# Token-shift mix rewritten as previous plus mu times difference: subtraction moved to GpSimd, and the Scalar, Vector and GpSimd schedules of the value stage and the last block re-timed

A Trainium2 kernel in raw Bass, reviewed for correctness before it was run.

## The reference

~~~python
import numpy as np
import jax
import jax.numpy as jnp
def _softmax(x, axis=-1):
    return jax.nn.softmax(x, axis=axis)
def _gelu(x):
    return jax.nn.gelu(x, approximate=True)
def _silu(x):
    return jax.nn.silu(x)
def _sigmoid(x):
    return jax.nn.sigmoid(x)
def _layernorm(x, axis=-1, eps=1e-05):
    m = jnp.mean(x, axis=axis, keepdims=True)
    v = jnp.var(x, axis=axis, keepdims=True)
    return (x - m) / jnp.sqrt(v + eps)
def _scatter_add(tgt, idx, src, axis=0):
    return tgt.at[idx].add(src)
def _segment_sum(src, seg, n):
    return jax.ops.segment_sum(src, seg, n)
kernel_name = 'mk_sandwich_d1_jaxref_r4_ea11cb'
def setup_inputs(seed: int=0):
    np.random.seed(seed)
    _w = jnp.asarray
    def _L0_attn_setup():
        import jax, jax.numpy as jnp
        import numpy as np
        D = 256
        K_LOW1 = D // 4
        K_LOW2 = D // 4
        def mix_precision_matmul(x, w):
            d = x.shape[-1]
            w1 = w[:K_LOW1]
            wh = w[K_LOW1:d - K_LOW2]
            w2 = w[d - K_LOW2:]
            y1 = jnp.matmul(x[..., :K_LOW1].astype(jnp.float16), w1.astype(jnp.float16)).astype(jnp.float32)
            yh = jnp.matmul(x[..., K_LOW1:d - K_LOW2], wh)
            y2 = jnp.matmul(x[..., d - K_LOW2:].astype(jnp.float16), w2.astype(jnp.float16)).astype(jnp.float32)
            return y1 + yh + y2
        key = jax.random.key(seed)
        k1, k2, k3, k4 = jax.random.split(key, 4)
        B, N, d = (8, 512, D)
        x = jax.random.normal(k1, (B, N, d), dtype=jnp.float32)
        weight_qkv = jax.random.normal(k2, (d, 3 * d), dtype=jnp.float32) * d ** (-0.5)
        out_w = jax.random.normal(k3, (d, d), dtype=jnp.float32) * d ** (-0.5)
        out_b = jax.random.normal(k4, (d,), dtype=jnp.float32) * 0.01
        return {'x': x, 'weight_qkv': weight_qkv, 'out_w': out_w, 'out_b': out_b}
    _L0_attn_in = _L0_attn_setup()
    def _L0_ffn_setup():
        import jax, jax.numpy as jnp
        import numpy as np
        DIM = 256
        def _reference_tuple_inner(x, W_r, W_k, W_v, mu_r, mu_k):
            B, T, C = x.shape
            x_prev = jnp.concatenate([jnp.zeros((B, 1, C), x.dtype), x[:, :-1, :]], axis=1)
            xr = mu_r * x + (1.0 - mu_r) * x_prev
            xk = mu_k * x + (1.0 - mu_k) * x_prev
            r = jax.nn.sigmoid(jnp.einsum('btc,dc->btd', xr, W_r))
            k = jnp.einsum('btc,dc->btd', xk, W_k)
            k_act = jnp.square(jax.nn.relu(k))
            out = r * jnp.einsum('btc,dc->btd', k_act, W_v)
            new_state = x[:, -1, :]
            return (out, new_state)
        key = jax.random.key(seed)
        ks = jax.random.split(key, 6)
        B, T, C = (8, 512, DIM)
        x = jax.random.normal(ks[0], (B, T, C), dtype=jnp.float32)
        s = 1.0 / np.sqrt(C)
        W_r = jax.random.uniform(ks[1], (C, C), jnp.float32, -s, s)
        W_k = jax.random.uniform(ks[2], (C, C), jnp.float32, -s, s)
        W_v = jax.random.uniform(ks[3], (C, C), jnp.float32, -s, s)
        mu_r = jax.random.uniform(ks[4], (C,), jnp.float32)
        mu_k = jax.random.uniform(ks[5], (C,), jnp.float32)
        return {'x': x, 'W_r': W_r, 'W_k': W_k, 'W_v': W_v, 'mu_r': mu_r, 'mu_k': mu_k}
    _L0_ffn_in = _L0_ffn_setup()
    _d = {'L0_attn_x': _L0_attn_in['x'], 'L0_attn_weight_qkv': _L0_attn_in['weight_qkv'], 'L0_attn_out_w': _L0_attn_in['out_w'], 'L0_attn_out_b': _L0_attn_in['out_b'], 'L0_ffn_W_r': _L0_ffn_in['W_r'], 'L0_ffn_W_k': _L0_ffn_in['W_k'], 'L0_ffn_W_v': _L0_ffn_in['W_v'], 'L0_ffn_mu_r': _L0_ffn_in['mu_r'], 'L0_ffn_mu_k': _L0_ffn_in['mu_k']}
    _x0 = _d['L0_attn_x']
    _d['L0_attn_x'] = jax.random.normal(jax.random.fold_in(jax.random.key(seed), 1), (4, 2048, 256), dtype=_x0.dtype)
    del _x0
    return _d
def reference(L0_attn_x, L0_attn_weight_qkv, L0_attn_out_w, L0_attn_out_b, L0_ffn_W_r, L0_ffn_W_k, L0_ffn_W_v, L0_ffn_mu_r, L0_ffn_mu_k):
    def _L0_attn_ref(x, weight_qkv, out_w, out_b):
        import jax, jax.numpy as jnp
        import numpy as np
        D = 256
        K_LOW1 = D // 4
        K_LOW2 = D // 4
        def mix_precision_matmul(x, w):
            d = x.shape[-1]
            w1 = w[:K_LOW1]
            wh = w[K_LOW1:d - K_LOW2]
            w2 = w[d - K_LOW2:]
            y1 = jnp.matmul(x[..., :K_LOW1].astype(jnp.float16), w1.astype(jnp.float16)).astype(jnp.float32)
            yh = jnp.matmul(x[..., K_LOW1:d - K_LOW2], wh)
            y2 = jnp.matmul(x[..., d - K_LOW2:].astype(jnp.float16), w2.astype(jnp.float16)).astype(jnp.float32)
            return y1 + yh + y2
        d = x.shape[-1]
        qkv = mix_precision_matmul(x, weight_qkv)
        q, k, v = jnp.split(qkv, 3, axis=-1)
        q = q / jnp.sqrt(jnp.asarray(d, dtype=q.dtype))
        qk = jnp.einsum('bqd,bkd->bqk', q, k)
        s = jax.nn.softmax(qk, axis=-1)
        y = jnp.einsum('bqk,bkd->bqd', s, v)
        return jnp.matmul(y, out_w.T) + out_b
    def _L0_ffn_ref(x, W_r, W_k, W_v, mu_r, mu_k):
        import jax, jax.numpy as jnp
        import numpy as np
        DIM = 256
        def _reference_tuple_inner(x, W_r, W_k, W_v, mu_r, mu_k):
            B, T, C = x.shape
            x_prev = jnp.concatenate([jnp.zeros((B, 1, C), x.dtype), x[:, :-1, :]], axis=1)
            xr = mu_r * x + (1.0 - mu_r) * x_prev
            xk = mu_k * x + (1.0 - mu_k) * x_prev
            r = jax.nn.sigmoid(jnp.einsum('btc,dc->btd', xr, W_r))
            k = jnp.einsum('btc,dc->btd', xk, W_k)
            k_act = jnp.square(jax.nn.relu(k))
            out = r * jnp.einsum('btc,dc->btd', k_act, W_v)
            new_state = x[:, -1, :]
            return (out, new_state)
        return _reference_tuple_inner(x, W_r, W_k, W_v, mu_r, mu_k)[0]
    x = L0_attn_x
    x = x + _layernorm(_L0_attn_ref(_layernorm(x, axis=-1), L0_attn_weight_qkv, L0_attn_out_w, L0_attn_out_b), axis=-1)
    x = x + _layernorm(_L0_ffn_ref(_layernorm(x, axis=-1), L0_ffn_W_r, L0_ffn_W_k, L0_ffn_W_v, L0_ffn_mu_r, L0_ffn_mu_k), axis=-1)
    return x
_drawn_inputs = setup_inputs
def setup_inputs(seed=0):
    import zlib
    import numpy as np
    out = dict(_drawn_inputs(seed))
    spreads = {}
    factors = {}
    for name, (base, spread) in spreads.items():
        noise = np.random.default_rng([zlib.crc32(name.encode()), seed]).standard_normal(out[name].shape)
        drawn = base * np.exp(spread * noise) if base else spread * noise
        out[name] = jnp.asarray(drawn.astype(out[name].dtype))
    for name, factor in factors.items():
        out[name] = (out[name] * factor).astype(out[name].dtype)
    return out
~~~

## The kernel before

This version passed the check below.

Parts that the change does not touch are left out, as marked.

~~~python
from contextlib import ExitStack
import concourse.bass as bass
from concourse import mybir
F32 = mybir.dt.float32
F32R = mybir.dt.float32r
F16 = mybir.dt.float16
ALU = mybir.AluOpType
ACT = mybir.ActivationFunctionType
P = 128
BLK = 512
EPS = 1e-5
def sandwich(nc, x, w_qkv, out_w, out_b, w_r, w_k, w_v, mu_r, mu_k, out):
    NB, N, D = x.shape
    LOW = D // 4
    HALVES = D // P
    NJ = N // BLK
    NT = BLK // P
    NC = N // BLK
    NKT = N // P
    UNITS = NT * NC
    SCALE = float(D) ** -0.5
    RING = 4
    AHEAD = 3
    XPER = 2
# ... lines 25 to 28 left out
    with ctx:
        def sb(name, shape, dt=F32):
            return ctx.enter_context(nc.sbuf_tensor(name, shape, dt))
        def sem(name):
            return ctx.enter_context(nc.semaphore(name))
        def bank(name):
            return ctx.enter_context(nc.psum_tensor(name, [P, BLK], F32))
        ident = sb("ident", [P, P])
        QK, OUT, KEY, REC, VAL = range(5)
        wt_hi = sb("wt_hi", [P, 5, HALVES, D], F32R)
        wt_lo = sb("wt_lo", [P, 5, HALVES, D], F32R)
        w_half = sb("w_half", [P, 3 * D], F16)
        bias_row = sb("bias_row", [P, D])
        mu = sb("mu", [P, 2, HALVES])
        one_minus_mu = sb("one_minus_mu", [P, 2, HALVES])
        minus_half = sb("minus_half", [P, NT])
        eps = sb("eps", [P, NT])
        zeros = sb("zeros", [P, NT])
        xin = sb("xin", [P, NJ, NT, D])
        x_half = sb("x_half", [P, NT, P], F16)
        xt_low = sb("xt_low", [P, N], F32R)
# ... lines 50 to 92 left out
        S = [bank(f"S{i}") for i in range(4)]
        T = S[2:] + S[:2]
        Y = [bank(f"Y{i}") for i in range(HALVES)]
        M = [bank(f"M{i}") for i in range(2)]
        def f32(ap):
            return ap.bitcast(F32)
        def pair(ap):
            return ap.rearrange("p (t d) -> p t d", t=2)
        qkv_in = sem("qkv_in"); w_in = sem("w_in"); vec_in = sem("vec_in"); mu_made = sem("mu_made")
        ident_zero = sem("ident_zero"); ident_made = sem("ident_made"); consts_made = sem("consts_made")
        w_half_made = sem("w_half_made"); w_rounded = sem("w_rounded"); w_turned = sem("w_turned")
        w_copied = sem("w_copied"); w_multiplied = sem("w_multiplied")
        w_hi_made = sem("w_hi_made"); w_lo_made = sem("w_lo_made")
        x_in = [sem(f"x_in{i}") for i in range(NJ)]
        pre_stats = sem("pre_stats"); pre_moments = sem("pre_moments"); pre_eps = sem("pre_eps")
# ... lines 108 to 115 left out
        sum_made = sem("sum_made"); inv_made = sem("inv_made"); o_done = sem("o_done"); att_made = sem("att_made")
        res_in = sem("res_in"); stored = sem("stored")
        stats = sem("stats"); moments = sem("moments"); eps_added = sem("eps_added"); mean_turned = sem("mean_turned")
        rstd_made = sem("rstd_made"); shift_made = sem("shift_made")
        att_normed = sem("att_normed"); res_made = sem("res_made"); mix_in_made = sem("mix_in_made")
        mix_in_turned = sem("mix_in_turned"); xt_made = sem("xt_made"); carried = sem("carried")
        prev_part = sem("prev_part"); mixed_made = sem("mixed_made"); xm_hi_made = sem("xm_hi_made")
        xm_lo_made = sem("xm_lo_made")
        key_done = sem("key_done"); relu_made = sem("relu_made"); sq_made = sem("sq_made"); sq_hi_made = sem("sq_hi_made")
        sq_lo_made = sem("sq_lo_made")
        rec_done = sem("rec_done"); rec_exp = sem("rec_exp"); rec_plus = sem("rec_plus"); rec_made = sem("rec_made")
        val_done = sem("val_done"); gated_made = sem("gated_made")
        g_stats = sem("g_stats"); g_moments = sem("g_moments"); g_eps_added = sem("g_eps_added")
# ... lines 129 to 131 left out
        EXPS = NT + 1
        stage_qkv = [probs[:, 0, h * 3 * D:(h + 1) * 3 * D] for h in range(HALVES)]
        stage_w = probs[:, 1, :].rearrange("p (w h c) -> p w h c", w=4, h=HALVES)
        STAGED = (out_w, w_k, w_r, w_v)
        turned_w = probs[:, 2, :].rearrange("p (w h c) -> p w h c", w=4, h=HALVES)
        W_BANKS = S + M + Y[:1]
        QK_BANK, OUT_BANK = Y[1], S[2]
        last = NB * NJ - 1
        PT = NT // 2
        last_res = probs[:, 2, 0:NT * D].rearrange("p (t d) -> p t d", t=NT)
        last_rec = probs[:, 3, 0:2 * BLK].rearrange("p (i c) -> p i c", i=2)
        def half_tiles(a):
            return range(a * PT, (a + 1) * PT)
        def half_cols(a):
            return slice(a * PT * P, (a + 1) * PT * P)
        block = ctx.enter_context(nc.Block())
        @block.sync
        def _(sp):
# ... lines 150 to 154 left out
            def block_io(g, at, following):
# ... lines 156 to 158 left out
                sp.dma_start(ob[at], gate[:, :, :]).then_inc(stored, 16)
            sp.dma_start(stage_qkv[0][0:LOW, :], w_qkv[D - LOW:D, :]).then_inc(qkv_in, 16)
            sp.dma_start(stage_qkv[0][LOW:P, :], w_qkv[0:LOW, :]).then_inc(qkv_in, 16)
            sp.dma_start(stage_qkv[1], w_qkv[LOW:D - LOW, :]).then_inc(qkv_in, 16)
            load_x(0, 0)
            load_x(0, 1)
            for i, w in enumerate(STAGED):
                sp.dma_start(stage_w[:, i], w.rearrange("(h p) c -> p h c", p=P)).then_inc(w_in, 16)
            for i in range(2, NJ):
                load_x(0, i)
            sp.dma_start(bias_row[:, :], out_b.rearrange("(a n) -> a n", a=1).broadcast_to([P, D])).then_inc(vec_in, 16)
            for i, m in enumerate((mu_r, mu_k)):
                for h in range(HALVES):
                    sp.dma_start(mu[:, i, h:h + 1], m[h * P:(h + 1) * P].rearrange("(p a) -> p a", a=1)).then_inc(vec_in, 16)
            sp.dma_start(x_res[:, :, :], xb[0, 0]).then_inc(res_in, 16)
            with sp.Fori(0, NB - 1) as b:
# ... lines 175 to 183 left out
            for a in range(2):
                tiles = slice(a * PT, (a + 1) * PT)
                sp.wait_ge(out_made, last * NT + (a + 1) * PT)
                sp.dma_start(ob[NB - 1, NJ - 1][:, tiles, :], gate[:, tiles, :]).then_inc(stored, 16)
            sp.wait_ge(stored, (NB * NJ + 1) * 16)
        @block.gpsimd
        def _(pool):
# ... lines 191 to 198 left out
            def rsqrt(p, i):
                n = p * 2 + i
                pool.wait_ge(moments, (n + 1) * NT)
                pool.tensor_tensor(var_eps[:, :], mv[:, :, 1], eps[:, :], ALU.add).then_inc(eps_added, 1)
                if i == 0:
                    pool.tensor_tensor(minus_mean[:, :], zeros[:, :], mv[:, :, 0], ALU.subtract).then_inc(mean_turned, 1)
                pool.wait_ge(eps_added, n + 1)
                pool.tensor_tensor(rstd[:, :], var_eps[:, :], minus_half[:, :], ALU.pow).then_inc(rstd_made, 1)
                if i == 0:
                    pool.wait_ge(rstd_made, n + 1)
                    pool.wait_ge(mean_turned, p + 1)
                    pool.tensor_tensor(shift[:, :], minus_mean[:, :], rstd[:, :], ALU.mult).then_inc(shift_made, 1)
            def gate_rsqrt(p):
                pool.wait_ge(g_moments, (p + 1) * NT)
                pool.tensor_tensor(gvar_eps[:, :], gmv[:, :, 1], eps[:, :], ALU.add).then_inc(g_eps_added, 1)
                pool.tensor_tensor(gminus_mean[:, :], zeros[:, :], gmv[:, :, 0], ALU.subtract).then_inc(g_mean_turned, 1)
                pool.wait_ge(g_eps_added, p + 1)
                pool.tensor_tensor(grstd[:, :], gvar_eps[:, :], minus_half[:, :], ALU.pow).then_inc(g_rstd_made, 1)
                pool.wait_ge(g_rstd_made, p + 1)
                pool.wait_ge(g_mean_turned, p + 1)
                pool.tensor_tensor(gshift[:, :], gminus_mean[:, :], grstd[:, :], ALU.mult).then_inc(g_shift_made, 1)
            def pre_rsqrt(n, i):
                pool.wait_ge(pre_moments, (n + 1) * NT)
                pool.tensor_tensor(pvar_eps[:, i, :], pmv[:, i, :, 1], eps[:, :], ALU.add).then_inc(pre_eps, 1)
                pool.wait_ge(pre_eps, n + 1)
                pool.tensor_tensor(prstd[:, i, :], pvar_eps[:, i, :], minus_half[:, :], ALU.pow).then_inc(pre_rstd, 1)
            def split_low(p, i):
                for h in range(HALVES):
                    pool.wait_ge(xm_hi_made, p * 4 + 2 * i + h + 1)
                    pool.tensor_tensor(xm_lo[:, i, h, :], mixed[:, i, h, :], f32(xm_hi[:, i, h, :]),
                                       ALU.subtract).then_inc(xm_lo_made, 1)
            def values_low(b, blocks):
                for i in blocks:
                    tiles = slice(i * NT, (i + 1) * NT)
                    pool.wait_ge(v_hi_made, b * NJ + i + 1)
                    pool.tensor_tensor(v_lo[:, tiles, :], xin[:, i, :, P:D], f32(v_hi[:, tiles, P:D]),
                                       ALU.subtract).then_inc(v_lo_made, 1)
            def finish(p):
                gate_rsqrt(p)
                add_residual(p)
            def add_residual(p):
                for t in range(NT):
                    pool.wait_ge(g_normed, p * NT + t + 1)
                    pool.tensor_tensor(gate[:, t, :], gate[:, t, :], res[:, t, :], ALU.add).then_inc(out_made, 1)
            def add_attention(p):
                pool.wait_ge(res_in, (p + 1) * 16)
                rsqrt(p, 0)
                for t in range(NT):
                    pool.wait_ge(att_normed, p * NT + t + 1)
                    pool.tensor_tensor(res[:, t, :], x_res[:, t, :], att[:, t, :], ALU.add).then_inc(res_made, 1)
                rsqrt(p, 1)
            def score_stage(g, post, older, first):
# ... lines 251 to 258 left out
            def carry(p, next_first):
                if next_first:
                    pool.memset(xt[:, :, 0:1], 0.0).then_inc(carried, 1)
                else:
                    pool.tensor_copy(xt[:, :, 0:1], xt[:, :, BLK:BLK + 1]).then_inc(carried, 1)
            def value_stage(g, post, next_x, next_first):
                p = g - 1
                if next_x is not None:
                    pre_rsqrt(next_x[0] * NJ + next_x[1], next_x[1])
                if post:
                    split_low(p, 0)
                if next_x is not None:
                    pre_rsqrt(next_x[0] * NJ + next_x[1] + 1, next_x[1] + 1)
                if post:
                    split_low(p, 1)
                    carry(p, next_first)
                    for m in range(HALVES):
                        pool.wait_ge(sq_made, p * 2 + m + 1)
                        pool.wait_ge(sq_hi_made, p * 2 + m + 1)
                        pool.tensor_tensor(yk_lo[:, m, :], mixed[:, 1, m, :], f32(yk_hi[:, m, :]),
                                           ALU.subtract).then_inc(sq_lo_made, 1)
            for i in range(NJ):
                pre_rsqrt(i, i)
            pool.memset(xt[:, :, 0:1], 0.0).then_inc(carried, 1)
            score_stage(0, False, False, 0)
            value_stage(0, False, None, False)
# ... lines 285 to 297 left out
            def half_rsqrt(i, a):
                n = last * 2 + 2 * i + a + 1
                t = slice(a * PT, (a + 1) * PT)
                pool.wait_ge(moments, (last * 2 + i) * NT + (a + 1) * PT)
                pool.tensor_tensor(var_eps[:, t], mv[:, t, 1], eps[:, t], ALU.add).then_inc(eps_added, 1)
                if i == 0:
                    pool.tensor_tensor(minus_mean[:, t], zeros[:, t], mv[:, t, 0], ALU.subtract).then_inc(mean_turned, 1)
                pool.wait_ge(eps_added, n)
                pool.tensor_tensor(rstd[:, t], var_eps[:, t], minus_half[:, t], ALU.pow).then_inc(rstd_made, 1)
                if i == 0:
                    pool.wait_ge(rstd_made, n)
                    pool.wait_ge(mean_turned, last + a + 1)
                    pool.tensor_tensor(shift[:, t], minus_mean[:, t], rstd[:, t], ALU.mult).then_inc(shift_made, 1)
            def half_gate_rsqrt(a):
                n = last + a + 1
                t = slice(a * PT, (a + 1) * PT)
                pool.wait_ge(g_moments, last * NT + (a + 1) * PT)
                pool.tensor_tensor(gvar_eps[:, t], gmv[:, t, 1], eps[:, t], ALU.add).then_inc(g_eps_added, 1)
                pool.tensor_tensor(gminus_mean[:, t], zeros[:, t], gmv[:, t, 0], ALU.subtract).then_inc(g_mean_turned, 1)
                pool.wait_ge(g_eps_added, n)
                pool.tensor_tensor(grstd[:, t], gvar_eps[:, t], minus_half[:, t], ALU.pow).then_inc(g_rstd_made, 1)
                pool.wait_ge(g_rstd_made, n)
                pool.wait_ge(g_mean_turned, n)
                pool.tensor_tensor(gshift[:, t], gminus_mean[:, t], grstd[:, t], ALU.mult).then_inc(g_shift_made, 1)
            gate_rsqrt(last - 1)
            for a in range(2):
                half_rsqrt(0, a)
            add_residual(last - 1)
            for a in range(2):
                half_rsqrt(1, a)
            for a in range(2):
                c = half_cols(a)
                for i in range(2):
                    for h in range(HALVES):
                        pool.wait_ge(xm_hi_made, last * 4 + a * 4 + i * 2 + h + 1)
                        pool.tensor_tensor(xm_lo[:, i, h, c], mixed[:, i, h, c], f32(xm_hi[:, i, h, c]),
                                           ALU.subtract).then_inc(xm_lo_made, 1)
            for a in range(2):
                c = half_cols(a)
                for m in range(HALVES):
                    pool.wait_ge(sq_made, last * 2 + a * 2 + m + 1)
                    pool.wait_ge(sq_hi_made, last * 2 + a * 2 + m + 1)
                    pool.tensor_tensor(yk_lo[:, m, c], mixed[:, 1, m, c], f32(yk_hi[:, m, c]),
                                       ALU.subtract).then_inc(sq_lo_made, 1)
            for a in range(2):
                half_gate_rsqrt(a)
        @block.scalar
        def _(act):
            def copy(out_, in_):
                return act.activation(out_, in_, ACT.Copy)
            def round_low(n, i, again=True):
                act.wait_ge(pre_normed, (n + 1) * NT)
                if again:
                    act.wait_ge(xn_made, n)
                copy(x_half[:, :, :], xin[:, i, :, 0:P]).then_inc(x_half_made, 1)
                act.wait_ge(x_half_made, n + 1)
                copy(xin[:, i, :, 0:P], x_half[:, :, :]).then_inc(xn_made, 1)
            def x_out_low(n, i, banks):
                act.wait_ge(x_turned, n + 1)
                copy(xt_low[:, i * BLK:(i + 1) * BLK], banks[0][:, :]).then_inc(xt_low_made, 1)
            def x_out_high(i, banks):
                copy(xt_hi[:, i * BLK:(i + 1) * BLK], banks[1][:, :]).then_inc(xt_hi_made, 1)
            def x_out(n, i, banks):
                x_out_low(n, i, banks)
                x_out_high(i, banks)
            def query_out(g, m, banks):
                act.wait_ge(q_done, g * HALVES + m + 1)
                copy(q_hi[:, m, :], banks[m][:, :]).then_inc(q_hi_made, 1)
            def queries_out(g, banks):
                for m in range(HALVES):
                    query_out(g, m, banks)
            def attention_out(p):
                act.wait_ge(pv_done, (p + 1) * NKT)
                for m in range(HALVES):
                    copy(yk_hi[:, m, :], Y[m][:, :]).then_inc(y_hi_made, 1)
            def next_batch(b):
                attention_out(b * NJ - 1)
# ... lines 375 to 382 left out
            def gate_norm(p):
                act.wait_ge(g_shift_made, p + 1)
                for t in range(NT):
                    act.activation(gate[:, t, :], gate[:, t, :], ACT.Identity, bias=gshift[:, t:t + 1],
                                   scale=grstd[:, t:t + 1]).then_inc(g_normed, 1)
            def attention_norm(p):
                act.wait_ge(shift_made, p + 1)
                for t in range(NT):
                    act.activation(att[:, t, :], att[:, t, :], ACT.Identity, bias=shift[:, t:t + 1],
                                   scale=rstd[:, t:t + 1]).then_inc(att_normed, 1)
            def before(p, i):
                for h in range(HALVES):
                    act.wait_ge(xt_made, p * 2 + h + 1)
                    act.activation(tmp[:, i, h, :], xt[:, h, 0:BLK], ACT.Copy,
                                   scale=one_minus_mu[:, i, h:h + 1]).then_inc(prev_part, 1)
            def split_high(p, i):
                for h in range(HALVES):
                    act.wait_ge(mixed_made, p * 4 + 2 * i + h + 1)
                    copy(xm_hi[:, i, h, :], mixed[:, i, h, :]).then_inc(xm_hi_made, 1)
            def mix_in_out(p):
                act.wait_ge(carried, p + 1)
                for h in range(HALVES):
                    act.wait_ge(mix_in_turned, p * 2 + h + 1)
                    copy(xt[:, h, 1:BLK + 1], M[h][:, :]).then_inc(xt_made, 1)
            def relu(p):
                act.wait_ge(mixed_made, p * 4 + 4)
                for m in range(HALVES):
                    act.wait_ge(key_done, p * 2 + m + 1)
                    act.activation(tmp[:, 1, m, :], M[m][:, :], ACT.Relu).then_inc(relu_made, 1)
            def squares(p):
                act.wait_ge(xm_lo_made, p * 4 + 4)
                for m in range(HALVES):
                    act.wait_ge(relu_made, p * 2 + m + 1)
                    act.activation(mixed[:, 1, m, :], tmp[:, 1, m, :], ACT.Square).then_inc(sq_made, 1)
                    act.activation(yk_hi[:, m, :], tmp[:, 1, m, :], ACT.Square).then_inc(sq_hi_made, 1)
            def receptance(p):
                for i in range(2):
                    act.wait_ge(rec_done, p * 2 + i + 1)
                    act.activation(tmp[:, 0, i, :], M[i][:, :], ACT.Exp, scale=-1.0).then_inc(rec_exp, 1)
            def score_stage(g, post, older, first):
                if post and first is None:
                    attention_out(g - 1)
                if first is not None:
# ... lines 426 to 429 left out
                if first is not None:
                    for i in range(NJ):
                        copy(v_hi[:, i * NT:(i + 1) * NT, :], xin[:, i, :, :]).then_inc(v_hi_made, 1)
                for t in range(NT - 1):
                    if post and t == 1:
# ... lines 435 to 437 left out
            def value_stage(g, post, next_x, next_query, next_b=None):
# ... lines 439 to 443 left out
                for kt in range(NKT):
                    act.wait_ge(p_turned, g * NKT + kt + 1)
                    if kt >= RING:
                        act.wait_ge(pv_done, g * NKT + kt - RING + 1)
                    copy(pt_hi[:, kt % RING, :], T[kt % 4][:, :]).then_inc(pt_hi_made, 1)
                    if kt == 0:
                        if next_query:
                            query_out(g + 1, 1, S)
                        if next_b is not None:
                            x_out_high(0, S)
                    if kt == 1:
                        softmax_exp(g, NT - 1, slice(BLK, N), part_sum[:, 1:2])
                    if post:
                        if kt == 2:
                            mix_in_out(p)
                        if kt == 3:
                            before(p, 0)
                        if kt == 4:
                            before(p, 1)
                        if kt == 5:
                            split_high(p, 0)
                        if kt == 6:
                            split_high(p, 1)
                        if kt == 9:
                            receptance(p)
                        if kt == 11:
                            relu(p)
                            squares(p)
                    if next_x is not None:
                        b, i = next_x
                        if kt == 8:
                            round_low(b * NJ + i, i)
                        if kt == 13:
                            round_low(b * NJ + i + 1, i + 1)
            act.wait_ge(qkv_in, 3 * 16)
            copy(w_half[:, :], stage_qkv[0]).then_inc(w_half_made, 1)
            act.wait_ge(w_half_made, 1)
            copy(stage_qkv[0], w_half[:, :]).then_inc(w_rounded, 1)
            def weight_turned(i):
                act.wait_ge(w_turned, i + 1)
                copy(turned_w[:, i], pair(W_BANKS[i][:, :])).then_inc(w_copied, 1)
            def weight_high(w, bank):
                copy(wt_hi[:, w], pair(bank[:, :])).then_inc(w_hi_made, 1)
            for i in range(3):
                weight_turned(i)
# ... lines 489 to 500 left out
            round_low(2, 2)
            x_out(1, 1, S[2:])
            round_low(3, 3)
            score_stage(0, False, False, 0)
            value_stage(0, False, None, True)
            score_stage(1, True, False, None)
            act.wait_ge(mu_made, 1)
            value_stage(1, True, None, True)
            with act.Fori(0, NB - 1) as b:
                for j in range(2, NJ):
                    score_stage(b * NJ + j, True, True, None)
                    value_stage(b * NJ + j, True, (b + 1, (j - 2) * XPER), j + 1 < NJ, b + 1 if j + 1 == NJ else None)
                next_batch(b + 1)
# ... lines 514 to 522 left out
            for a in range(2):
                act.wait_ge(shift_made, last + a + 1)
                for t in half_tiles(a):
                    act.activation(att[:, t, :], att[:, t, :], ACT.Identity, bias=shift[:, t:t + 1],
                                   scale=rstd[:, t:t + 1]).then_inc(att_normed, 1)
            def half_mix_in_out(a):
                start = a * PT * P
                act.wait_ge(mix_in_turned, last * 2 + a + 1)
                for h in range(HALVES):
                    copy(xt[:, h, 1 + start:1 + start + PT * P], pair(Y[a][:, :])[:, h, :]).then_inc(xt_made, 1)
                for i in range(2):
                    for h in range(HALVES):
                        act.wait_ge(xt_made, last * 2 + a * 2 + h + 1)
                        act.activation(tmp[:, i, h, half_cols(a)], xt[:, h, start:start + PT * P], ACT.Copy,
                                       scale=one_minus_mu[:, i, h:h + 1]).then_inc(prev_part, 1)
            def half_split_high(a, i):
                c = half_cols(a)
                for h in range(HALVES):
                    act.wait_ge(mixed_made, last * 4 + a * 4 + i * 2 + h + 1)
                    copy(xm_hi[:, i, h, c], mixed[:, i, h, c]).then_inc(xm_hi_made, 1)
            def half_squares(a):
                c = half_cols(a)
                act.wait_ge(key_done, last * 2 + a + 1)
                for m in range(HALVES):
                    act.activation(tmp[:, 1, m, c], pair(S[a][:, :])[:, m, :], ACT.Relu).then_inc(relu_made, 1)
                act.wait_ge(xm_lo_made, last * 4 + a * 4 + 4)
                for m in range(HALVES):
                    act.wait_ge(relu_made, last * 2 + a * 2 + m + 1)
                    act.activation(mixed[:, 1, m, c], tmp[:, 1, m, c], ACT.Square).then_inc(sq_made, 1)
                    act.activation(yk_hi[:, m, c], tmp[:, 1, m, c], ACT.Square).then_inc(sq_hi_made, 1)
            act.wait_ge(carried, last + 1)
            half_mix_in_out(0)
            half_split_high(0, 0)
            half_split_high(0, 1)
            half_mix_in_out(1)
            half_split_high(1, 0)
            half_split_high(1, 1)
            for a in range(2):
                act.wait_ge(rec_done, last * 2 + a + 1)
                act.activation(last_rec[:, a, :], S[2 + a][:, :], ACT.Exp, scale=-1.0).then_inc(rec_exp, 1)
                half_squares(a)
            for a in range(2):
                act.wait_ge(g_shift_made, last + a + 1)
                for t in half_tiles(a):
                    act.activation(gate[:, t, :], gate[:, t, :], ACT.Identity, bias=gshift[:, t:t + 1],
                                   scale=grstd[:, t:t + 1]).then_inc(g_normed, 1)
        @block.vector
        def _(dve):
            def low_part(out_lo, psum, hi):
                return dve.tensor_tensor(out_lo, psum, f32(hi), ALU.subtract)
            def pre_stat(b, i):
                dve.wait_ge(x_in[i], (b + 1) * 48)
                for t in range(NT):
# ... lines 576 to 580 left out
            def pre_norm(b, i):
                dve.wait_ge(pre_rstd, b * NJ + i + 1)
                for t in range(NT):
                    o = xin[:, i, t, :]
                    dve.tensor_scalar(o, o, pmv[:, i, t, 0:1], prstd[:, i, t:t + 1],
                                      ALU.subtract, ALU.mult).then_inc(pre_normed, 1)
            def x_low(n, i, banks):
                cols = slice(i * BLK, (i + 1) * BLK)
# ... lines 589 to 618 left out
            def attention(p, t):
                dve.wait_ge(o_done, p * 2 + t // 2 + 1)
                dve.wait_ge(inv_made, p + 1)
                dve.scalar_tensor_tensor(out=att[:, t, :], in0=M[t // 2][:, (t % 2) * D:(t % 2 + 1) * D],
                                         scalar=inv_sum[:, t:t + 1], in1=bias_row[:, :],
                                         op0=ALU.mult, op1=ALU.add).then_inc(att_made, 1)
            def tile_moments(p, i):
                dve.wait_ge(stats, (p * 2 + i + 1) * NT)
# ... lines 627 to 634 left out
                dve.bn_stats(st[:, t, :], res[:, t, :]).then_inc(stats, 1)
            def mix_in(p):
                dve.wait_ge(rstd_made, p * 2 + 2)
                for t in range(NT):
                    dve.tensor_scalar(att[:, t, :], res[:, t, :], mv[:, t, 0:1], rstd[:, t:t + 1],
                                      ALU.subtract, ALU.mult).then_inc(mix_in_made, 1)
            def mixes(p, i):
                for h in range(HALVES):
                    dve.wait_ge(prev_part, p * 4 + 2 * i + h + 1)
                    dve.scalar_tensor_tensor(out=mixed[:, i, h, :], in0=xt[:, h, 1:BLK + 1], scalar=mu[:, i, h:h + 1],
                                             in1=tmp[:, i, h, :], op0=ALU.mult, op1=ALU.add).then_inc(mixed_made, 1)
            def one_plus(p):
                for i in range(2):
                    dve.wait_ge(rec_exp, p * 2 + i + 1)
                    dve.tensor_scalar(tmp[:, 0, i, :], tmp[:, 0, i, :], 1.0, None, ALU.add).then_inc(rec_plus, 1)
            def sigmoid(p, t):
                i, cols = t // 2, slice((t % 2) * D, (t % 2 + 1) * D)
                dve.wait_ge(rec_plus, p * 2 + i + 1)
                dve.reciprocal(tmp[:, 0, i, cols], tmp[:, 0, i, cols]).then_inc(rec_made, 1)
            def gated(p, older):
                for i in range(2):
# ... lines 656 to 659 left out
                    dve.tensor_tensor(gate[:, 2 * i:2 * i + 2, :], pair(M[i][:, :]), pair(tmp[:, 0, i, :]),
                                      ALU.mult).then_inc(gated_made, 1)
            def gated_stats(p):
                for t in range(NT):
# ... lines 664 to 705 left out
            def value_stage(g, post, older, next_x, next_query, next_b=None):
                p = g - 1
                for kt in range(NKT):
                    dve.wait_ge(pt_hi_made, g * NKT + kt + 1)
                    low_part(pt_lo[:, kt % RING, :], T[kt % 4][:, :], pt_hi[:, kt % RING, :]).then_inc(pt_lo_made, 1)
                    if kt == 0 and next_query:
                        queries_low(g + 1, S)
                    if kt == 0 and next_b is not None:
                        x_low(next_b * NJ, 0, S)
                    if post:
                        if kt == 4:
                            mixes(p, 0)
                        if kt == 5:
                            mixes(p, 1)
                        if kt == 10:
                            one_plus(p)
                        if 10 <= kt < 10 + NT:
                            sigmoid(p, kt - 10)
                        if kt == 15:
                            gated(p, older)
                    if next_x is not None:
                        b, i = next_x
                        if kt == 1:
                            pre_stat(b, i)
                        if kt == 3:
                            pre_norm(b, i)
                        if kt == 6:
                            pre_stat(b, i + 1)
                        if kt == 8:
                            pre_norm(b, i + 1)
            def weight_low(i):
                w, src = ((QK, QK_BANK), *zip((KEY, REC, VAL), W_BANKS[4:]), (OUT, OUT_BANK))[i]
                dve.wait_ge(w_hi_made, i + 1)
                low_part(wt_lo[:, w], pair(src[:, :]), wt_hi[:, w]).then_inc(w_lo_made, 1)
# ... lines 740 to 749 left out
            pre_stat(0, 3)
            pre_norm(0, 2)
            queries_low(0, M)
            pre_norm(0, 3)
            x_low(1, 1, S[2:])
            dve.wait_ge(vec_in, (1 + 2 * HALVES) * 16)
            dve.tensor_scalar(one_minus_mu[:, :, :], mu[:, :, :], -1.0, 1.0, ALU.mult, ALU.add).then_inc(mu_made, 1)
            score_stage(0, False, False, 0)
            value_stage(0, False, False, None, True)
            score_stage(1, True, False, None)
            value_stage(1, True, False, None, True)
            with dve.Fori(0, NB - 1) as b:
                for j in range(2, NJ):
# ... lines 763 to 773 left out
            def half_moments(i, a):
                dve.wait_ge(stats, (last * 2 + i) * NT + (a + 1) * PT)
                dve.sem_inc(waited, 1)
                for t in half_tiles(a):
# ... lines 778 to 788 left out
            for a in range(2):
                for t in half_tiles(a):
                    dve.wait_ge(att_normed, last * NT + t + 1)
                    dve.tensor_tensor(last_res[:, t, :], x_res[:, t, :], att[:, t, :], ALU.add).then_inc(res_made, 1)
                for t in half_tiles(a):
                    dve.wait_ge(res_made, last * NT + t + 1)
                    dve.bn_stats(st[:, t, :], last_res[:, t, :]).then_inc(stats, 1)
                half_moments(1, a)
            for a in range(2):
                dve.wait_ge(rstd_made, last * 2 + 2 + a + 1)
                for t in half_tiles(a):
                    dve.tensor_scalar(att[:, t, :], last_res[:, t, :], mv[:, t, 0:1], rstd[:, t:t + 1],
                                      ALU.subtract, ALU.mult).then_inc(mix_in_made, 1)
            for a in range(2):
                start = a * PT * P
                for i in range(2):
                    for h in range(HALVES):
                        dve.wait_ge(prev_part, last * 4 + a * 4 + i * 2 + h + 1)
                        dve.scalar_tensor_tensor(out=mixed[:, i, h, half_cols(a)], in0=xt[:, h, 1 + start:1 + start + PT * P],
                                                 scalar=mu[:, i, h:h + 1], in1=tmp[:, i, h, half_cols(a)],
                                                 op0=ALU.mult, op1=ALU.add).then_inc(mixed_made, 1)
            for a in range(2):
                dve.wait_ge(rec_exp, last * 2 + a + 1)
                dve.tensor_scalar(last_rec[:, a, :], last_rec[:, a, :], 1.0, None, ALU.add).then_inc(rec_plus, 1)
                dve.wait_ge(rec_plus, last * 2 + a + 1)
                dve.reciprocal(last_rec[:, a, :], last_rec[:, a, :]).then_inc(rec_made, PT)
            dve.wait_ge(stored, last * 16)
            for a in range(2):
                dve.wait_ge(val_done, last * 2 + a + 1)
                dve.wait_ge(rec_made, last * NT + (a + 1) * PT)
                dve.tensor_tensor(gate[:, a * PT:(a + 1) * PT, :], pair(M[a][:, :]), pair(last_rec[:, a, :]),
                                  ALU.mult).then_inc(gated_made, 1)
                dve.wait_ge(gated_made, last * 2 + a + 1)
                for t in half_tiles(a):
                    dve.bn_stats(gst[:, t, :], gate[:, t, :]).then_inc(g_stats, 1)
                dve.wait_ge(g_stats, last * NT + (a + 1) * PT)
                dve.sem_inc(waited, 1)
                for t in half_tiles(a):
                    dve.bn_aggr(gmv[:, t, :], gst[:, t, :]).then_inc(g_moments, 1)
            for t in range(NT):
                dve.wait_ge(g_normed, last * NT + t + 1)
                dve.tensor_tensor(gate[:, t, :], gate[:, t, :], last_res[:, t, :], ALU.add).then_inc(out_made, 1)
        @block.tensor
        def _(pe):
# ... lines 833 to 981 left out
            multiply_weights(0, 1, QK_BANK)
            pe.wait_ge(w_in, 4 * 16)
            for i in range(3, len(sources)):
                turn_weight(i)
# ... lines 986 to 1022 left out
            for a in range(2):
                pe.wait_ge(mix_in_made, last * NT + (a + 1) * PT)
                for h in range(HALVES):
                    for t in half_tiles(a):
# ... lines 1027 to 1043 left out
_INS = ["L0_attn_x", "L0_attn_weight_qkv", "L0_attn_out_w", "L0_attn_out_b", "L0_ffn_W_r", "L0_ffn_W_k",
        "L0_ffn_W_v", "L0_ffn_mu_r", "L0_ffn_mu_k"]
def kernel(**inputs):
# ... lines 1047 to 1051 left out
    for name in _INS:
        a = np.ascontiguousarray(inputs[name])
        arrays[f"in_{name}"] = a
        args.append(nc.dram_tensor(f"in_{name}", a.shape, mybir.dt.from_np(a.dtype), kind="ExternalInput").ap())
    shape = arrays["in_L0_attn_x"].shape
    out = nc.dram_tensor("out_x", shape, F32, kind="ExternalOutput").ap()
# ... lines 1058 to 1061 left out
~~~

## The change

The token mix `mu*x + (1-mu)*x_prev` becomes `x_prev + mu*(x - x_prev)`, so one difference per half serves both the receptance and the key mix. GpSimd computes the difference into `tmp[:, 0]`, and the Vector engine finishes each mix with one `scalar_tensor_tensor`. This removes four ScalarE passes per block, the `one_minus_mu` table and its semaphore. The freed slots let the mixes, high splits and next-batch normalisation spread over the `kt` steps of the value stage.

~~~diff
--- before.py
+++ after.py
@@ -39,9 +39,8 @@
         wt_lo = sb("wt_lo", [P, 5, HALVES, D], F32R)
         w_half = sb("w_half", [P, 3 * D], F16)
         bias_row = sb("bias_row", [P, D])
         mu = sb("mu", [P, 2, HALVES])
-        one_minus_mu = sb("one_minus_mu", [P, 2, HALVES])
         minus_half = sb("minus_half", [P, NT])
         eps = sb("eps", [P, NT])
         zeros = sb("zeros", [P, NT])
         xin = sb("xin", [P, NJ, NT, D])
@@ -97,9 +96,9 @@
         def f32(ap):
             return ap.bitcast(F32)
         def pair(ap):
             return ap.rearrange("p (t d) -> p t d", t=2)
-        qkv_in = sem("qkv_in"); w_in = sem("w_in"); vec_in = sem("vec_in"); mu_made = sem("mu_made")
+        qkv_in = sem("qkv_in"); w_in = sem("w_in"); vec_in = sem("vec_in");
         ident_zero = sem("ident_zero"); ident_made = sem("ident_made"); consts_made = sem("consts_made")
         w_half_made = sem("w_half_made"); w_rounded = sem("w_rounded"); w_turned = sem("w_turned")
         w_copied = sem("w_copied"); w_multiplied = sem("w_multiplied")
         w_hi_made = sem("w_hi_made"); w_lo_made = sem("w_lo_made")
@@ -118,9 +117,9 @@
         stats = sem("stats"); moments = sem("moments"); eps_added = sem("eps_added"); mean_turned = sem("mean_turned")
         rstd_made = sem("rstd_made"); shift_made = sem("shift_made")
         att_normed = sem("att_normed"); res_made = sem("res_made"); mix_in_made = sem("mix_in_made")
         mix_in_turned = sem("mix_in_turned"); xt_made = sem("xt_made"); carried = sem("carried")
-        prev_part = sem("prev_part"); mixed_made = sem("mixed_made"); xm_hi_made = sem("xm_hi_made")
+        diff_made = sem("diff_made"); mixed_made = sem("mixed_made"); xm_hi_made = sem("xm_hi_made")
         xm_lo_made = sem("xm_lo_made")
         key_done = sem("key_done"); relu_made = sem("relu_made"); sq_made = sem("sq_made"); sq_hi_made = sem("sq_hi_made")
         sq_lo_made = sem("sq_lo_made")
         rec_done = sem("rec_done"); rec_exp = sem("rec_exp"); rec_plus = sem("rec_plus"); rec_made = sem("rec_made")
@@ -226,8 +225,13 @@
                 for h in range(HALVES):
                     pool.wait_ge(xm_hi_made, p * 4 + 2 * i + h + 1)
                     pool.tensor_tensor(xm_lo[:, i, h, :], mixed[:, i, h, :], f32(xm_hi[:, i, h, :]),
                                        ALU.subtract).then_inc(xm_lo_made, 1)
+            def differences(p):
+                for h in range(HALVES):
+                    pool.wait_ge(xt_made, p * 2 + h + 1)
+                    pool.tensor_tensor(tmp[:, 0, h, :], xt[:, h, 1:BLK + 1], xt[:, h, 0:BLK],
+                                       ALU.subtract).then_inc(diff_made, 1)
             def values_low(b, blocks):
                 for i in blocks:
                     tiles = slice(i * NT, (i + 1) * NT)
                     pool.wait_ge(v_hi_made, b * NJ + i + 1)
@@ -265,12 +269,13 @@
                 p = g - 1
                 if next_x is not None:
                     pre_rsqrt(next_x[0] * NJ + next_x[1], next_x[1])
                 if post:
-                    split_low(p, 0)
+                    differences(p)
                 if next_x is not None:
                     pre_rsqrt(next_x[0] * NJ + next_x[1] + 1, next_x[1] + 1)
                 if post:
+                    split_low(p, 0)
                     split_low(p, 1)
                     carry(p, next_first)
                     for m in range(HALVES):
                         pool.wait_ge(sq_made, p * 2 + m + 1)
@@ -326,8 +331,13 @@
             for a in range(2):
                 half_rsqrt(1, a)
             for a in range(2):
                 c = half_cols(a)
+                start = a * PT * P
+                for h in range(HALVES):
+                    pool.wait_ge(xt_made, last * 2 + a * 2 + h + 1)
+                    pool.tensor_tensor(tmp[:, 0, h, c], xt[:, h, 1 + start:1 + start + PT * P],
+                                       xt[:, h, start:start + PT * P], ALU.subtract).then_inc(diff_made, 1)
                 for i in range(2):
                     for h in range(HALVES):
                         pool.wait_ge(xm_hi_made, last * 4 + a * 4 + i * 2 + h + 1)
                         pool.tensor_tensor(xm_lo[:, i, h, c], mixed[:, i, h, c], f32(xm_hi[:, i, h, c]),
@@ -389,24 +399,17 @@
                 act.wait_ge(shift_made, p + 1)
                 for t in range(NT):
                     act.activation(att[:, t, :], att[:, t, :], ACT.Identity, bias=shift[:, t:t + 1],
                                    scale=rstd[:, t:t + 1]).then_inc(att_normed, 1)
-            def before(p, i):
-                for h in range(HALVES):
-                    act.wait_ge(xt_made, p * 2 + h + 1)
-                    act.activation(tmp[:, i, h, :], xt[:, h, 0:BLK], ACT.Copy,
-                                   scale=one_minus_mu[:, i, h:h + 1]).then_inc(prev_part, 1)
-            def split_high(p, i):
-                for h in range(HALVES):
-                    act.wait_ge(mixed_made, p * 4 + 2 * i + h + 1)
-                    copy(xm_hi[:, i, h, :], mixed[:, i, h, :]).then_inc(xm_hi_made, 1)
+            def split_high(p, i, h):
+                act.wait_ge(mixed_made, p * 4 + 2 * i + h + 1)
+                copy(xm_hi[:, i, h, :], mixed[:, i, h, :]).then_inc(xm_hi_made, 1)
             def mix_in_out(p):
                 act.wait_ge(carried, p + 1)
                 for h in range(HALVES):
                     act.wait_ge(mix_in_turned, p * 2 + h + 1)
                     copy(xt[:, h, 1:BLK + 1], M[h][:, :]).then_inc(xt_made, 1)
             def relu(p):
-                act.wait_ge(mixed_made, p * 4 + 4)
                 for m in range(HALVES):
                     act.wait_ge(key_done, p * 2 + m + 1)
                     act.activation(tmp[:, 1, m, :], M[m][:, :], ACT.Relu).then_inc(relu_made, 1)
             def squares(p):
@@ -415,8 +418,9 @@
                     act.wait_ge(relu_made, p * 2 + m + 1)
                     act.activation(mixed[:, 1, m, :], tmp[:, 1, m, :], ACT.Square).then_inc(sq_made, 1)
                     act.activation(yk_hi[:, m, :], tmp[:, 1, m, :], ACT.Square).then_inc(sq_hi_made, 1)
             def receptance(p):
+                act.wait_ge(mixed_made, p * 4 + 4)
                 for i in range(2):
                     act.wait_ge(rec_done, p * 2 + i + 1)
                     act.activation(tmp[:, 0, i, :], M[i][:, :], ACT.Exp, scale=-1.0).then_inc(rec_exp, 1)
             def score_stage(g, post, older, first):
@@ -455,24 +459,18 @@
                         softmax_exp(g, NT - 1, slice(BLK, N), part_sum[:, 1:2])
                     if post:
                         if kt == 2:
                             mix_in_out(p)
-                        if kt == 3:
-                            before(p, 0)
-                        if kt == 4:
-                            before(p, 1)
-                        if kt == 5:
-                            split_high(p, 0)
-                        if kt == 6:
-                            split_high(p, 1)
+                        if 4 <= kt < 8:
+                            split_high(p, (kt - 4) // HALVES, kt % HALVES)
                         if kt == 9:
                             receptance(p)
                         if kt == 11:
                             relu(p)
                             squares(p)
                     if next_x is not None:
                         b, i = next_x
-                        if kt == 8:
+                        if kt == 10:
                             round_low(b * NJ + i, i)
                         if kt == 13:
                             round_low(b * NJ + i + 1, i + 1)
             act.wait_ge(qkv_in, 3 * 16)
@@ -503,9 +501,8 @@
             round_low(3, 3)
             score_stage(0, False, False, 0)
             value_stage(0, False, None, True)
             score_stage(1, True, False, None)
-            act.wait_ge(mu_made, 1)
             value_stage(1, True, None, True)
             with act.Fori(0, NB - 1) as b:
                 for j in range(2, NJ):
                     score_stage(b * NJ + j, True, True, None)
@@ -529,13 +526,8 @@
                 start = a * PT * P
                 act.wait_ge(mix_in_turned, last * 2 + a + 1)
                 for h in range(HALVES):
                     copy(xt[:, h, 1 + start:1 + start + PT * P], pair(Y[a][:, :])[:, h, :]).then_inc(xt_made, 1)
-                for i in range(2):
-                    for h in range(HALVES):
-                        act.wait_ge(xt_made, last * 2 + a * 2 + h + 1)
-                        act.activation(tmp[:, i, h, half_cols(a)], xt[:, h, start:start + PT * P], ACT.Copy,
-                                       scale=one_minus_mu[:, i, h:h + 1]).then_inc(prev_part, 1)
             def half_split_high(a, i):
                 c = half_cols(a)
                 for h in range(HALVES):
                     act.wait_ge(mixed_made, last * 4 + a * 4 + i * 2 + h + 1)
@@ -551,11 +543,11 @@
                     act.activation(mixed[:, 1, m, c], tmp[:, 1, m, c], ACT.Square).then_inc(sq_made, 1)
                     act.activation(yk_hi[:, m, c], tmp[:, 1, m, c], ACT.Square).then_inc(sq_hi_made, 1)
             act.wait_ge(carried, last + 1)
             half_mix_in_out(0)
+            half_mix_in_out(1)
             half_split_high(0, 0)
             half_split_high(0, 1)
-            half_mix_in_out(1)
             half_split_high(1, 0)
             half_split_high(1, 1)
             for a in range(2):
                 act.wait_ge(rec_done, last * 2 + a + 1)
@@ -637,13 +629,12 @@
                 dve.wait_ge(rstd_made, p * 2 + 2)
                 for t in range(NT):
                     dve.tensor_scalar(att[:, t, :], res[:, t, :], mv[:, t, 0:1], rstd[:, t:t + 1],
                                       ALU.subtract, ALU.mult).then_inc(mix_in_made, 1)
-            def mixes(p, i):
-                for h in range(HALVES):
-                    dve.wait_ge(prev_part, p * 4 + 2 * i + h + 1)
-                    dve.scalar_tensor_tensor(out=mixed[:, i, h, :], in0=xt[:, h, 1:BLK + 1], scalar=mu[:, i, h:h + 1],
-                                             in1=tmp[:, i, h, :], op0=ALU.mult, op1=ALU.add).then_inc(mixed_made, 1)
+            def mix(p, i, h):
+                dve.wait_ge(diff_made, p * 2 + h + 1)
+                dve.scalar_tensor_tensor(out=mixed[:, i, h, :], in0=tmp[:, 0, h, :], scalar=mu[:, i, h:h + 1],
+                                         in1=xt[:, h, 0:BLK], op0=ALU.mult, op1=ALU.add).then_inc(mixed_made, 1)
             def one_plus(p):
                 for i in range(2):
                     dve.wait_ge(rec_exp, p * 2 + i + 1)
                     dve.tensor_scalar(tmp[:, 0, i, :], tmp[:, 0, i, :], 1.0, None, ALU.add).then_inc(rec_plus, 1)
@@ -712,12 +703,10 @@
                         queries_low(g + 1, S)
                     if kt == 0 and next_b is not None:
                         x_low(next_b * NJ, 0, S)
                     if post:
-                        if kt == 4:
-                            mixes(p, 0)
-                        if kt == 5:
-                            mixes(p, 1)
+                        if 3 <= kt < 7:
+                            mix(p, (kt - 3) // HALVES, (kt - 3) % HALVES)
                         if kt == 10:
                             one_plus(p)
                         if 10 <= kt < 10 + NT:
                             sigmoid(p, kt - 10)
@@ -726,12 +715,12 @@
                     if next_x is not None:
                         b, i = next_x
                         if kt == 1:
                             pre_stat(b, i)
-                        if kt == 3:
+                        if kt == 2:
+                            pre_stat(b, i + 1)
+                        if kt == 7:
                             pre_norm(b, i)
-                        if kt == 6:
-                            pre_stat(b, i + 1)
                         if kt == 8:
                             pre_norm(b, i + 1)
             def weight_low(i):
                 w, src = ((QK, QK_BANK), *zip((KEY, REC, VAL), W_BANKS[4:]), (OUT, OUT_BANK))[i]
@@ -752,9 +741,8 @@
             queries_low(0, M)
             pre_norm(0, 3)
             x_low(1, 1, S[2:])
             dve.wait_ge(vec_in, (1 + 2 * HALVES) * 16)
-            dve.tensor_scalar(one_minus_mu[:, :, :], mu[:, :, :], -1.0, 1.0, ALU.mult, ALU.add).then_inc(mu_made, 1)
             score_stage(0, False, False, 0)
             value_stage(0, False, False, None, True)
             score_stage(1, True, False, None)
             value_stage(1, True, False, None, True)
@@ -799,14 +787,15 @@
                 for t in half_tiles(a):
                     dve.tensor_scalar(att[:, t, :], last_res[:, t, :], mv[:, t, 0:1], rstd[:, t:t + 1],
                                       ALU.subtract, ALU.mult).then_inc(mix_in_made, 1)
             for a in range(2):
+                c = half_cols(a)
                 start = a * PT * P
                 for i in range(2):
                     for h in range(HALVES):
-                        dve.wait_ge(prev_part, last * 4 + a * 4 + i * 2 + h + 1)
-                        dve.scalar_tensor_tensor(out=mixed[:, i, h, half_cols(a)], in0=xt[:, h, 1 + start:1 + start + PT * P],
-                                                 scalar=mu[:, i, h:h + 1], in1=tmp[:, i, h, half_cols(a)],
+                        dve.wait_ge(diff_made, last * 2 + a * 2 + h + 1)
+                        dve.scalar_tensor_tensor(out=mixed[:, i, h, c], in0=tmp[:, 0, h, c], scalar=mu[:, i, h:h + 1],
+                                                 in1=xt[:, h, start:start + PT * P],
                                                  op0=ALU.mult, op1=ALU.add).then_inc(mixed_made, 1)
             for a in range(2):
                 dve.wait_ge(rec_exp, last * 2 + a + 1)
                 dve.tensor_scalar(last_rec[:, a, :], last_rec[:, a, :], 1.0, None, ALU.add).then_inc(rec_plus, 1)
~~~

## The check

The check is the build for the chip, then a run in the instruction-level simulator with its race detector on. The run must end, and the outputs must be finite and agree with the reference within bounds. The ways it can end:

A. it passes
B. a data race: two accesses to the same memory (SBUF, PSUM or DRAM) that nothing orders, a PSUM bank conflict among them
C. a semaphore race: a wait that different increments can meet, or an increment or clear that is not ordered with a wait and can change what the wait sees
D. deadlock or hang: instructions wait on each other for ever, whether the build finds the cycle, the simulator stops, or the run times out
E. NaN or inf turns up in an output or on the way
F. wrong values: finite, but they differ from the reference by more than the check allows
G. a read of memory that was never written or still holds another tile's data, or an access out of bounds
H. the build refuses the kernel: no space, an operand or instruction that the hardware rules do not allow, or a check of the builder such as low-precision accumulation
I. the chip stops the program with an error

## The review, before the run

**tmp[:, 0], the shared difference.** Pool writes it in `differences(p)`. The previous user is `gated(p-1)` on DVE. Pool is ordered after it because `gate_rsqrt(p-1)` waits on `g_moments` in the preceding score stage. The chain mix_in, PE turn, `mix_in_out`, `xt_made` orders it as well.

DVE reads it twice per half after `dve.wait_ge(diff_made, p * 2 + h + 1)`. The next writer is the Exp in `receptance`, which now opens with `act.wait_ge(mixed_made, p * 4 + 4)`, so all four mixes have read it.

**tmp[:, 1].** The mixes no longer touch it, so dropping the `mixed_made` wait from `relu` is sound. Its old readers, the squares of p-1, are covered by `sq_hi_made`, then Pool, `sq_lo_made`, PE and `key_done`. `receptance` has also already waited for the mixes.

**xt and the carried column.** DVE now reads `xt[:, h, 0:BLK]`, and `carry` overwrites column 0. `carry` follows `split_low(p, 1)`, which needs `xm_hi_made` at p*4+4. That needs `mixed_made` at p*4+4, so every mix is finished. `mix_in_out(p+1)` waits on `carried` at p+2, so its write follows all readers. Pool reading its own carried column is ordered through `carried`, ACT and `xt_made`.

**Counts.**
- `xt_made` and `diff_made` each rise by 2 per ordinary block.
- In the last block each rises by 4, and the waits are last*2 + a*2 + h + 1.
- `mixed_made` and `xm_hi_made` still rise in the order i, h (then a, i, h at the end). DVE steps kt 3..6 and ACT steps kt 4..7 both visit (0,0), (0,1), (1,0), (1,1).

**Blocking order in the value stage.**
- DVE stops at kt 3 for `diff_made`. Pool needs only the kt 1 statistics and ACT's kt 2 `mix_in_out` for it. DVE's kt 3 low part already needs `pt_hi` 3, which ACT makes after that copy, so there is no new cycle.
- ACT's split at kt 4 needs DVE's kt 3.
- `split_low(p, 0)` now sits behind `pre_rsqrt` of the second x block. That would be dangerous with the old kt 6 statistics, but `pre_stat(b, i + 1)` moved to kt 2.
- `pre_norm` at kt 7 and 8 and `round_low` at kt 10 and 13 each follow their producers.
- The second key split is now at ACT kt 7 instead of 6. The key product reuses the M banks after the Exp of kt 9, so it cannot need the split earlier than ACT reaches it.

**Back-to-back pre_stat calls.** The setup already runs `pre_stat(0, 3)` before `pre_norm(0, 2)`, so two statistics passes without a norm between them are an accepted pattern. The loads of both x blocks must be issued without depending on later steps; the sync loop is hidden, but XPER = 2 points to adjacent loads.

**PSUM M banks.** `xm_hi_made` is still incremented by ACT after both M copies in program order, so the receptance product keeps its protection.

**Last block.** Half 0 reads xt columns 0..256. ACT's early `half_mix_in_out(1)` writes 257..512, which is disjoint. Half 1's previous column 256 comes from half 0's copy. Pool runs diff(0), low(0), diff(1), low(1); ACT runs both copies and then the splits; DVE runs a = 0 then a = 1. These close without a cycle.

**Removed names.** `one_minus_mu`, `mu_made` and `prev_part` lose both their producers and their visible consumers. DVE still waits on `vec_in` before reading `mu`.

**Numerics.** The rewrite is algebraically identical in fp32. The rounding of a difference of normalised values is negligible.

**Least trusted place.** ACT now waits for `mix_in_turned` of half 1 before splitting half 0. If the hidden PE tail did half 0's products before turning half 1, this would deadlock. The turns go to separate banks `Y[a]`, and DVE makes both halves of `mix_in` before any mix, so a separate turning loop is far more likely.

Chances: A 86%, B 4%, C 1%, D 5%, E 1%, F 1%, G 1%, H 1%, I 0%.

Forecast: A

## The result

The version passed the check.

## Which parts matter

Each of these was run through the same check:

- the change without its part at lines 230 to 330 (from `def values_low(b, blocks):`) of the kernel before: deadlocked ("DeadlockException: Deadlock detected! / simulate(): machine quiescent with 58 timeline(s) still parked — deadlock: /   core 0 I-1024: parked on SemWait { wait: SyncWait { sync_type: semaphore, id: 162, ant_name: Some("mixed_made"), wait_mode: sem_ge_imm, wait_value: Some(1), wait_reg: None }, receive_overhead_ns: 8 }")

## Why

The rewrite makes `tmp[:, 0]` a shared operand and routes every mix through Pool. It passes because each new dependency has an increment placed early enough.

**Pool to DVE, the new link.** The only producer of `diff_made` is Pool. The run without the Pool part decides that this link is needed: it deadlocked, with a timeline parked on `mixed_made` at value 1.
- Among the printed waits, that value occurs only in `split_high(0, 0, 0)`. ACT reaches it at `kt` 4 of `value_stage(1, ...)`, after that step's `pt_hi` copy.
- The increment it needs is in DVE's `mix(0, 0, 0)`, at `kt` 3 after that step's low part. That call first executes `dve.wait_ge(diff_made, p * 2 + h + 1)`, that is 1.
- With `differences` removed, nothing increments `diff_made`, so DVE stops there and ACT behind it. This is a missing producer, not a cycle. The printed message shows only the `mixed_made` park; the DVE park is read from the code.

**Position in Pool's stream.** `differences(p)` comes after the first `pre_rsqrt` and before the second, and `split_low(p, 0)` comes after both.
- The first `pre_rsqrt` needs `pre_stat(b, i)`, which DVE runs at `kt` 1, before its first mix at `kt` 3.
- Slip, not run: putting `split_low(p, 0)` ahead of `differences(p)` closes a ring. Pool waits for `xm_hi_made`, ACT for `mixed_made`, DVE for `diff_made`, and Pool has not yet reached that increment.
- Slip, not run: putting the second `pre_rsqrt` ahead of `differences(p)` with the old statistics at `kt` 6. DVE's mix at `kt` 3 precedes `pre_stat` at `kt` 6, so DVE would wait for Pool and Pool for DVE.

**Column 0 of `xt`.** DVE now reads `xt[:, h, 0:BLK]`, and `carry` overwrites column 0.
- `carry(p, next_first)` follows `split_low(p, 1)`, whose last wait is `xm_hi_made` at p*4+4. ACT makes that increment only after `mixed_made` reaches p*4+4, so all four mixes have read the column.
- Slip, not run: moving `carry` up beside `differences` would leave DVE's read unordered with Pool's write.

**`tmp[:, 0]` read by both mixes.** The next writer is the Exp in `receptance`. ACT has already waited for `mixed_made` p*4+4 in `split_high(p, 1, 1)` at `kt` 7, and `receptance` repeats that wait at `kt` 9. The previous reader, `gated(p-1)`, is finished before the write, through `mix_in`, the transposes and `xt_made`. For the last block, `gate_rsqrt(last - 1)` also shows it.

**Last block.**
- Half 1's copy writes columns 257..512. Half 0's mixes and difference read 0..256, so the early `half_mix_in_out(1)` overlaps nothing.
- Half 1 reads column 256 from half 0's copy. The wait `last * 2 + a * 2 + h + 1` is last*2+3 or more for a = 1, which covers it.
- `tmp[:, 0, h, c]` is not reused here, because the Exp goes to `last_rec`.

**Counts.** `diff_made` rises by 2 per ordinary block and by 4 in the last one. `mixed_made` and `xm_hi_made` keep their totals and their order of (i, h).

**Not settled.** Only the Pool part was left out in a run. No run shows whether the moves of `pre_stat`, `pre_norm`, `round_low` or `half_mix_in_out(1)` matter one by one. The PE lines are mostly not printed; the pass shows only that their order fits.

## On a chip

The pass does not settle speed. The Trainium skill's SBUF page says that a Vector instruction with two SBUF inputs and a GpSimd instruction that reads SBUF exclude each other through a shared port, and the change puts a two-input SBUF subtraction on Pool beside DVE mixes that take two SBUF tensors, as they did before the change. Nothing shown points to a wrong result on a chip; no chip run is shown.

## The review in hindsight

The forecast was right. The steps that decided it were the walk through the blocking order of Pool, DVE and ACT, and the check that `carry` sits behind `split_low(p, 1)`, whose wait covers all four mixes. The place it trusted least, ACT waiting for half 1's turn before splitting half 0, is closed by the pass.

One step was looser than it sounds. It said that `split_low(p, 0)` behind the second `pre_rsqrt` "would be dangerous with the old kt 6 statistics". No printed line makes a cycle there: DVE's path to `kt` 6 needs `diff_made` and `pt_hi_made`, and ACT's splits on that path need only `mixed_made`. The PE waits, which also gate that path, are not printed, so the danger is neither shown nor ruled out. The earlier kernel kept `split_low(p, 1)` behind that same `pre_rsqrt`, with statistics at `kt` 6, and passed. On the printed lines, the order that matters is `differences(p)` before the second `pre_rsqrt`, or statistics that come before the first mix.

It also credited the new wait at the head of `receptance` with protecting `tmp[:, 0]`. The ordering it stated holds, but ACT had already waited for the same count in `split_high(p, 1, 1)`, so the new line is redundant.

## What to carry to other kernels

When a step moves to another engine, place its new increment in that engine's program order and check that nothing ahead of it waits on work that depends on the same increment. The run without Pool's part shows how a missing increment surfaces: the message printed a waiter on a different semaphore, one link further down the chain. When two buffers become one shared operand, or a reader's range shifts by a column, find the next writer of those bytes and the wait that covers the last reader.
